# Recurrent block, gated MLP, convolution mixing and mixture of experts

A Trainium2 kernel in raw Bass, and a series of changes to it. Each change is traced through the code, then its result is given.

The kernel takes 16 sequences in four groups through a pipelined `step(gh, gt, gs)`: the head group runs the recurrent block and MLP, the tail group the convolution mixing, and a third group the shared expert and routing. Each engine has its own program, and explicit semaphores order them, with `Steps` counting increments per group. The tensor engine works in eight PSUM banks, `tb`, `mb` and `kb`, which the vector and scalar engines read out before they are written again. After the groups, Pool gathers rows for 32 pairs of experts through a ring, the experts run, and Pool scatters the results to DRAM. The last part sums six expert rows per token, split over the tensor, vector and Pool engines, and normalises each block.

## The inputs

The reference program's inputs, by name, type and shape:

~~~text
x: float32 [16, 128, 256]
ctx_2048: float32 [16, 128, 256]
L0_attn_norm1_w: float32 [256]
L0_attn_left_W: float32 [256, 256]
L0_attn_left_b: float32 [256]
L0_attn_right_W: float32 [256, 256]
L0_attn_right_b: float32 [256]
L0_attn_conv_w: float32 [4, 256]
L0_attn_conv_b: float32 [256]
L0_attn_ga_W: float32 [256, 256]
L0_attn_ga_b: float32 [256]
L0_attn_gx_W: float32 [256, 256]
L0_attn_gx_b: float32 [256]
L0_attn_a_param: float32 [256]
L0_attn_out_W: float32 [256, 256]
L0_attn_out_b: float32 [256]
L0_attn_norm2_w: float32 [256]
L0_attn_up1_W: float32 [256, 768]
L0_attn_up1_b: float32 [768]
L0_attn_up2_W: float32 [256, 768]
L0_attn_up2_b: float32 [768]
L0_attn_down_W: float32 [768, 256]
L0_attn_down_b: float32 [256]
L0_xattn_ssm_kernel: float32 [16, 256]
L0_xattn_D: float32 [16]
L0_ffn_gate_w: float32 [64, 256]
L0_ffn_w_gate: float32 [64, 256, 176]
L0_ffn_w_up: float32 [64, 256, 176]
L0_ffn_w_down: float32 [64, 176, 256]
L0_ffn_sh_gate: float32 [352, 256]
L0_ffn_sh_up: float32 [352, 256]
L0_ffn_sh_down: float32 [256, 352]
~~~

## The kernel

This version passes the check below. Parts that the changes do not touch are left out, as marked.

~~~python
from contextlib import ExitStack
import concourse.bass as bass
from concourse import mybir
F32 = mybir.dt.float32
I32 = mybir.dt.int32
ALU = mybir.AluOpType
ACT = mybir.ActivationFunctionType
AX = mybir.AxisListType
P = 128
B, S, D = 16, 128, 256
T = B * S
C = D // P
G = 4
NB = B // G
TG = NB * S
F = 768
FJ = F // P
HD = 8
HEADS = S // HD
CH = 2 * HEADS
CH_DVE = 22
PAIRS = HD * (HD + 1) // 2
PW = PAIRS * NB
E, FE, CAP, TOPK = 64, 176, 64, 6
FH = FE // 2
FS = 352
FSC = [128, 128, 96]
EP = E // 2
FA = 64
FB = FH - FA
RING = 8
DRING = 6
WRING = 17
W_X2, W_CONV = 8, 3
ROW = D + 2 * E
NY = T * TOPK
HALF = TOPK * D // 2
NBLK = T // P
KW = P - 1 + D
DVE_SUMS = (3, 7, 11, 15)
POOL_SUMS = (2, 9)
PE_SUMS = tuple(b for b in range(NBLK) if b not in DVE_SUMS + POOL_SUMS)
EPS_RMS, EPS_LN, LRU_C = 1e-8, 1e-5, 8.0
COLS = {}
# ... lines 45 to 47 left out
NCOLS = sum(n for _, n in COLS.values())
DOFF = [sum(HD - k for k in range(d)) for d in range(HD)]
class Steps:
    def __init__(self, sem, per):
        self.sem, self.per = sem, per
    def begin(self, g):
        self.base, self.n = self.per * g, 0
    def did(self, ins):
        ins.then_inc(self.sem, 1)
        self.n += 1
        return self.base + self.n
    def end(self):
        assert self.n == self.per, (self.n, self.per)
class Shared:
    pass
def build(nc, x, ctx_in, cols_in, outb_in, downb_in, d_in, kpad_in, wlr_in, wg_in, wo_in, wup_in, wdn_in,
# ... lines 64 to 69 left out
    v.rows_dram = nc.dram_tensor("rows_dram", (T + P, ROW), F32, kind="Internal").ap()
    v.taps_dram = nc.dram_tensor("taps_dram", (HEADS, KW), F32, kind="Internal").ap()
    v.y_dram = nc.dram_tensor("y_dram", (NY, D), F32, kind="Internal").ap()
    v.u_dram = nc.dram_tensor("u_dram", (T, D), F32, kind="Internal").ap()
    with ExitStack() as stack:
        def sb(name, shape, dt=F32):
            return stack.enter_context(nc.sbuf_tensor(name, shape, dt))
        def sem(name):
            return stack.enter_context(nc.semaphore(name))
        v.cols = sb("cols", [P, NCOLS])
        v.outb, v.downb = sb("outb", [P, D]), sb("downb", [P, D])
        v.d_sb = sb("d_sb", [HEADS, 1])
        v.ident = sb("ident", [P, P])
        v.zeros = sb("zeros", [P, HALF])
        v.table = sb("table", [P, 1])
        v.eps_rms, v.eps_ln, v.one = sb("eps_rms", [P, 1]), sb("eps_ln", [P, 1]), sb("one", [P, 1])
        v.lru = sb("lru", [P, 3, C])
        v.tnum = sb("tnum", [P, NB])
        v.trash = sb("trash", [P, 1])
        v.ybase = sb("ybase", [P, EP])
        v.rank = sb("rank", [P, EP])
        v.wsh = sb("wsh", [P, C, 2 * FS])
        v.wshd = sb("wshd", [P, len(FSC), D])
        v.wgate = sb("wgate", [P, C, E])
# ... lines 94 to 108 left out
        def take(n, region=None):
            v = (arena if region is None else region)[:, at[0]:at[0] + n]
            at[0] += n
            return v
# ... lines 113 to 193 left out
        v.tb = [stack.enter_context(nc.psum_tensor(f"tb{k}", [P, 512], F32)) for k in range(2)]
        v.mb = [stack.enter_context(nc.psum_tensor(f"mb{k}", [P, 512], F32)) for k in range(4)]
        v.kb = [stack.enter_context(nc.psum_tensor(f"kb{k}", [P, 512], F32)) for k in range(2)]
# ... lines 197 to 212 left out
def col(v, name, k, p=P):
    o, n = COLS[name]
    assert k < n
    return v.cols[0:p, o + k:o + k + 1]
def conv_bank(v, h, head):
    if head and h >= 12:
        return (v.tb[0], v.tb[1], v.kb[1], v.mb[0])[h - 12]
    return v.mb[h % 4]
def wait(e, sem, value):
    if not (isinstance(value, int) and value <= 0):
        e.wait_ge(sem, value)
def wait_apart(e, v, sem, value):
    if not isinstance(value, int):
        value = e.to_reg(value)
        e.wait_ge(v.s["consts_s"], 1)
    e.wait_ge(sem, value)
# ... lines 229 to 234 left out
def sync_program(nc, block, v):
    s = v.s
    @block.sync
    def _(e):
# ... lines 239 to 244 left out
        def load_ctx(g):
            if not (isinstance(g, int) and g == 0):
                wait_apart(e, v, s["kv_ready"], 4 * g)
            e.dma_start(v.ctxT[:], v.ctx_in[bass.ds(g, 1)].rearrange("o p c n -> (o p) c n")).then_inc(s["ctx_in_s"], 16)
# ... lines 249 to 252 left out
        e.dma_start(v.wlr, v.wlr_in).then_inc(s["w_lr"], 16)
        e.dma_start(v.outb[:], v.outb_in.to_broadcast((P, D))).then_inc(s["consts_in"], 16)
        e.dma_start(v.downb[:], v.downb_in.to_broadcast((P, D))).then_inc(s["consts_in"], 16)
        e.dma_start(v.wg, v.wg_in).then_inc(s["w_gates"], 16)
        e.dma_start(v.wo, v.wo_in).then_inc(s["w_out"], 16)
# ... lines 258 to 263 left out
        k = v.taps_dram[0:HEADS, 0:1]
        e.dma_start(v.hankel, bass.AP(k.tensor, k.offset, [[1, P], [KW, HEADS], [1, 2 * P]])).then_inc(s["tables"], 16)
        for dst, src in ((v.wgate[:], v.wgate_in), (v.wsh[:], v.wsh_in), (v.wshd[:], v.wshd_in)):
            e.dma_start(dst, src).then_inc(s["shw_in"], 16)
# ... lines 268 to 287 left out
        for p in range(2, 2 + W_X2):
            load_pair(p, v.ring[p], f"load{p}")
        e.wait_ge(s["conv_done"], HEADS * G)
        for p in range(2 + W_X2, 2 + W_X2 + W_CONV):
            load_pair(p, v.ring[p], f"load{p}")
# ... lines 293 to 301 left out
        for r in range(DRING):
            e.wait_ge(s[f"scat{r}"], 16 * len(range(r, EP, DRING)))
        for b in range(NBLK):
            e.dma_start(v.yin[b], v.y_dram[b * P * TOPK:(b + 1) * P * TOPK, :].rearrange("(s k) d -> s (k d)", k=TOPK)).then_inc(s[f"load{b}"], 16)
        for b in range(NBLK):
            e.wait_ge(s["f_s"], b + 1)
            e.dma_start(v.out[b], v.fin[:, b, :]).then_inc(s["out_s"], 16)
        e.wait_ge(s["out_s"], 16 * NBLK)
HDVE = 12
RDVE = 8
QSTEPS = 2 * HD - 1
QPART = 3
PDVE = 17
LAG = 4
def pool_program(nc, block, v):
    s = v.s
    psteps = Steps(s["qpool"], QSTEPS)
    @block.gpsimd
    def _(e):
# ... lines 321 to 323 left out
        e.affine_select(out=v.ident[:], in_=v.ident[:], compare_op=ALU.not_equal, fill=1.0, base=0,
                        pattern=[[-1, P]], channel_multiplier=1).then_inc(s["idn"], 1)
        e.memset(v.flip[:], 0.0).then_inc(s["flip_s"], 1)
        e.wait_ge(s["flip_s"], 1)
        e.affine_select(out=v.flip[:], in_=v.flip[:], compare_op=ALU.not_equal, fill=1.0, base=1 - P,
                        pattern=[[E, 2], [1, E]], channel_multiplier=1).then_inc(s["flip_s"], 1)
        e.iota(v.tnum[:], pattern=[[-S, NB]], base=4096, channel_multiplier=-1, allow_small_or_imprecise_dtypes=True)
        e.iota(v.trash[:], pattern=[[1, 1]], base=T, channel_multiplier=1,
               allow_small_or_imprecise_dtypes=True).then_inc(s["tnum_s"], 1)
        e.dma_start(v.rows_dram[T:T + P, :], v.zeros[:, 0:ROW]).then_inc(s["rows_out"], 16)
        e.wait_ge(s["consts_in"], 16 * 3)
        def products(gt, hb):
            wait(e, s["ctx_in_s"], 16 * gt + 16)
            wait(e, s["conv_done"], HEADS * gt + 4 * (hb - 1))
            cx = v.ctxT[:].rearrange("p c (h n) -> p c h n", h=HEADS)[:, :, 4 * hb:4 * hb + 4, :]
            for d in range(HD):
# ... lines 340 to 343 left out
        def step(gh, gt, gs):
            if gt is not None:
                if gh is not None:
                    wait(e, s["cvs"], 8 * gh + 8)
                products(gt, 2)
                products(gt, 3)
            if gs is not None:
                rows_out(gs)
            if gh is not None:
                wait(e, s["x_in"], 16 * gh + 16)
                if gt is not None:
                    wait(e, s["x1n_s"], 4 * gh)
                e.tensor_tensor(v.xo, v.xin, v.outb[:, None, :].to_broadcast((P, NB, D)), ALU.add)\
                    .then_inc(s["xo_s"], 1)
                if gt is not None:
                    wait(e, s["x2_s"], 4 * gh)
                e.tensor_tensor(v.xs, v.xin, v.downb[:, None, :].to_broadcast((P, NB, D)), ALU.add)\
                    .then_inc(s["xs_s"], 1)
                products(gh, 0)
                products(gh, 1)
                wait(e, s["x1_s"], 2 * gh + 2)
                wait(e, s["x1n_s"], 4 * gh + 4)
                wait(e, s["xs_s"], 2 * gh + 1)
                e.tensor_tensor(v.xs, v.xs, v.xo, ALU.add).then_inc(s["xs_s"], 1)
            if gt is not None:
                psteps.begin(gt)
                wait(e, s["conv_evac"], HEADS * gt + HEADS)
                wait(e, s["q_s"], 2 * gt + 2)
                for f in query_products(e, v, psteps, slice(CH_DVE, CH)):
                    f()
                psteps.end()
            if gs is not None:
                store_sums(gs)
        def rows_out(g):
            wait(e, s["rows_s"], g + 1)
            e.dma_start(v.rows_dram[bass.ds(g * TG, TG), :].rearrange("(b s) n -> s b n", s=S), v.rows[:])\
                .then_inc(s["rows_out"], 16)
        def store_sums(g):
            wait(e, s["sh_s"], 2 * g + 2)
            e.dma_start(v.u_dram.rearrange("(b s) d -> s b d", s=S)[:, bass.ds(g * NB, NB), :], v.us[:]).then_inc(s["sums_out"], 16)
        over_groups(e, step)
        def gather(p):
            r = p % RING
            if p >= RING:
                e.wait_ge(s["g_tr"], p - RING + 1)
                e.wait_ge(s["yi_s"], p - RING + 1)
                e.wait_ge(s["prob_s"], p - RING + 1)
            e.indirect_dma_start(out=v.xg[r], out_offset=None, in_=v.rows_dram[:, :],
                                 in_offset=bass.IndirectOffsetOnAxis(ap=v.idx_all[:, p:p + 1], axis=0))\
                .then_inc(s[f"gat{r}"], 16)
        def scatter(p):
            r = p % DRING
            e.wait_ge(s["dout_s"], p + 1)
            e.wait_ge(s["yi_s"], p + 1)
            e.indirect_dma_start(out=v.y_dram[:, :], out_offset=bass.IndirectOffsetOnAxis(ap=v.y_all[:, p:p + 1], axis=0),
                                 in_=v.dout[:, r, :], in_offset=None, bounds_check=NY - 1, oob_is_err=False)\
                .then_inc(s[f"scat{r}"], 16)
# ... lines 401 to 406 left out
        e.wait_ge(s["zero_out"], 16 * 16)
        for i in range(EP + LAG):
            if i + RING < EP:
                gather(i + RING)
            if i >= LAG:
                scatter(i - LAG)
        def added(ins):
            ins.then_inc(s["pool_f"], 1)
        for n, b in enumerate(POOL_SUMS):
            y, o = v.yin[b], block_sum(v, b)
            e.wait_ge(s[f"load{b}"], y_landed(b))
            e.wait_ge(s["u_in"], 16)
            added(e.tensor_tensor(y[:, 0:HALF], y[:, 0:HALF], y[:, HALF:2 * HALF], ALU.add))
            e.wait_ge(s["pool_f"], 3 * n + 1)
            added(e.tensor_tensor(y[:, 0:D], y[:, 0:D], y[:, D:2 * D], ALU.add))
            e.wait_ge(s["pool_f"], 3 * n + 2)
            added(e.tensor_tensor(o, y[:, 0:D], y[:, 2 * D:3 * D], ALU.add))
            e.wait_ge(s["pool_f"], 3 * n + 3)
            e.tensor_tensor(o, o, v.yu[:, b, :], ALU.add).then_inc(s["sum_pool"], 1)
def act_program(nc, block, v):
    s = v.s
    mb, kb = v.mb, v.kb
    @block.scalar
    def _(e):
# ... lines 431 to 447 left out
        def taps_turned(n0, banks):
            for n, bank in enumerate(banks):
                e.wait_ge(s["turned"], n0 + n + 1)
                e.activation(v.toep[:, 2 * (n0 + n):2 * (n0 + n) + 2, :], bank[:].rearrange("p (h n) -> p h n", h=2), ACT.Copy)\
                    .then_inc(s["toep_s"], 1)
        def step(gh, gt, gs):
            head, tail = gh is not None, gt is not None
            def conv_out(h):
                wait(e, s["conv_done"], HEADS * gt + h + 1)
                e.activation(v.ycv[:, :, h, :], conv_bank(v, h, head)[:, 0:C * PW].rearrange("p (c n) -> p c n", c=C), ACT.Copy)\
                    .then_inc(s["conv_evac"], 1)
            def mean_square(src, dst, name):
                for b in range(NB):
                    last = e.activation(v.xn[:, b, :], src[:, b, :], ACT.Square, accum_out=dst[:, b:b + 1])
                last.then_inc(s[name], 1)
# ... lines 463 to 481 left out
                    e.activation(v.rtv[:, c, :, 3:], mb[c][:].rearrange("p (b n) -> p b n", b=NB), ACT.Identity,
                                 bias=col(v, "right_b", c)).then_inc(s["right_s"], 1)
                for c in range(C):
                    wait(e, s["lr_done"], 4 * gh + C + c + 1)
                    e.activation(v.left[:, c, :], mb[C + c][:], ACT.Gelu, bias=col(v, "left_b", c)).then_inc(s["left_s"], 1)
            if tail:
                for h in range(8) if head else range(8, 12):
                    conv_out(h)
            if head:
                for k in range(2 * C):
                    wait(e, s["gates_done"], 4 * gh + k + 1)
                    e.activation(v.ri[:, k, :], v.mb[k][:], ACT.Sigmoid, bias=col(v, ("ga_b", "gx_b")[k // C], k % C))\
                        .then_inc(s["gate_s"], 1)
# ... lines 495 to 543 left out
            if tail:
                wait(e, s["logit_read"], gt + 1)
                e.activation(v.logit[:], v.logit[:], ACT.Exp).then_inc(s["exp_s"], 1)
        over_groups(e, step)
        for f in range(len(FSC)):
# ... lines 549 to 573 left out
        def deviation(b):
            e.wait_ge(s["aggr_s"], b + 1)
            e.activation(v.sdF[:, b:b + 1], v.mvF[:, b, 1:2], ACT.Sqrt, bias=v.eps_ln[:]).then_inc(s["fsd"], 1)
        def normalise(b):
            e.wait_ge(s["shF_s"], b + 1)
            e.activation(v.fin[:, b, :], block_sum(v, b), ACT.Identity, bias=v.shF[:, b:b + 1], scale=v.isF[:, b:b + 1])\
                .then_inc(s["f_s"], 1)
# ... lines 581 to 585 left out
def y_landed(b):
    return 64 * len(range(b, EP, WRING)) + 16
def block_sum(v, b):
    if b in DVE_SUMS + POOL_SUMS:
        return v.ysum[:, (DVE_SUMS + POOL_SUMS).index(b), :]
    return (v.tb + v.mb + v.kb)[PE_SUMS.index(b) % 8][:, 0:D]
def pe_program(nc, block, v):
# ... lines 593 to 595 left out
    def _(e):
        def transposes(src, k, done, banks=tb):
            for b in range(2):
                for c in range(C):
                    last = e.transpose(banks[k][:, (b * C + c) * P:(b * C + c + 1) * P], src[:, 2 * k + b, c * P:(c + 1) * P],
                                       v.ident[:])
            last.then_inc(s[done], 1)
        def dense(bank, w, n0, rhs, done):
            for c in range(C):
                last = e.matmul(bank, w[:, c, n0:n0 + P], rhs[:, c, :], start=(c == 0), stop=(c == C - 1))
            last.then_inc(s[done], 1)
        def keep_clock(bank, n):
            for _ in range(n):
                e.matmul(bank[:], v.ident[:], v.zeros[:, 0:512], start=True, stop=True)
        e.wait_ge(s["idn"], 3)
        keep_clock(mb[0], 8)
        NF = len(FSC)
        def shared_up(g, f, free):
            n, banks = FSC[f], ((mb[0], mb[1]), (mb[2], mb[3]), (kb[0], kb[1]))[f]
            for k in range(2):
                wait(e, *free[k])
                for c in range(C):
                    last = e.matmul(banks[k][0:n, :], v.wsh[:, c, k * FS + f * P:k * FS + f * P + n],
                                    v.x3T[:, c, :], start=(c == 0), stop=(c == C - 1))
                last.then_inc(s["shu_done"], 1)
        def shared_down(g, banks):
            for k in banks:
                for b in range(2):
                    for f, n in enumerate(FSC):
                        t0 = (2 * k + b) * S
                        last = e.matmul(kb[k][:, b * D:(b + 1) * D], v.shh[0:n, f, t0:t0 + S], v.wshd[0:n, f, :],
                                        start=(f == 0), stop=(f == NF - 1))
                last.then_inc(s["shd_done"], 1)
        def votes_by_expert(g):
            for b in range(NB):
                last = e.transpose(kb[0][0:E, b * S:(b + 1) * S], v.votes[:, b, :], v.ident[:])
            last.then_inc(s["vote_tr"], 1)
        def turn_taps(n0, banks):
            for n, bank in enumerate(banks):
                e.matmul(bank[:], v.flip[:], v.hankel[:, 2 * (n0 + n):2 * (n0 + n) + 2, :], start=True, stop=True).then_inc(s["turned"], 1)
        def step(gh, gt, gs):
            head, tail = gh is not None, gt is not None
            def conv(h):
                if h % 4 == 0:
                    wait(e, s["kv_ready"], 4 * gt + h // 4 + 1)
                o = conv_bank(v, h, head)
                k = v.kv[:, h // 4 % 2, :, h % 4, :]
                e.matmul(o[:, 0:PW], v.toep[:, h, 0:P], k[:, 0, :], start=True, stop=True)
                e.matmul(o[:, PW:2 * PW], v.toep[:, h, P:2 * P], k[:, 0, :], start=True, stop=False)
                e.matmul(o[:, PW:2 * PW], v.toep[:, h, 0:P], k[:, 1, :], start=False, stop=True)\
                    .then_inc(s["conv_done"], 1)
            def features(g):
                wait(e, s["xn_s"], 4 * g + 4)
                for k in range(2):
                    transposes(v.xn, k, "x_tr", mb)
# ... lines 651 to 657 left out
            if tail:
                e.wait_ge(s["toep_s"], HEADS // 2)
                for h in range(4):
                    if head:
                        wait(e, s["right_s"] if h < 2 else s["left_s"], 2 * gh + h % 2 + 1)
                    conv(h)
                for h in range(4, 8):
                    wait(e, s["conv_evac"], HEADS * gt + h - 3)
                    conv(h)
                wait(e, s["x2_s"], 4 * gt + 4)
                wait(e, s["x3T_s"], 2 * gt)
                wait(e, s["logit_read"], gt)
                for k in range(2):
                    transposes(v.x2, k, "x2_tr")
                if not head:
                    for h in range(8, 12):
                        wait(e, s["conv_evac"], HEADS * gt + h - 3)
                        conv(h)
            if head:
                wait(e, s["cvs"], 8 * gh + 8)
                e.wait_ge(s["w_gates"], 16)
                for k in range(4):
                    if tail:
                        wait(e, s["conv_evac"], HEADS * gt + 5 + k)
                    else:
                        wait(e, s["right_s"] if k < 2 else s["left_s"], 2 * gh + k % 2 + 1)
                    dense(mb[k][:], v.wg, k * P, v.cv, "gates_done")
            if head and tail:
                for h in range(8, 12):
                    wait(e, s["gate_s"], 4 * gh + h - 7)
                    conv(h)
                wait(e, s["y_s"], 2 * gh)
            if gs is not None:
                if not head:
                    wait(e, s["y_s"], 2 * gt + 2)
                wait(e, s["dve_r"], RDVE * gt)
                votes_by_expert(gs)
            if head and tail:
                wait(e, s["q_s"], 2 * gt + 2)
                for h in range(12, 15):
                    conv(h)
                wait(e, s["conv_evac"], HEADS * gt + 9)
                conv(15)
            elif tail:
                for h in range(12, 16):
                    wait(e, s["conv_evac"], HEADS * gt + h - 3)
                    conv(h)
            if gs is not None:
                for f in range(2):
                    banks_free = (16, 10, 11, 12) if head else (13, 14, 15, 16)
                    shared_up(gs, f, [(s["conv_evac"], HEADS * gt + banks_free[2 * f + k]) for k in range(2)])
            if head:
                if gs is None:
                    if tail:
                        wait(e, s["conv_evac"], HEADS * gt + HEADS)
                        keep_clock(mb[3], 5)
                    else:
                        e.wait_ge(s["flip_s"], 2)
                        e.wait_ge(s["tables"], 16)
                        turn_taps(0, (kb[0], kb[1], tb[0], tb[1]))
                        wait(e, s["gate_s"], 4 * gh + 4)
                        turn_taps(4, mb)
                        e.wait_ge(s["toep_s"], 2)
                wait(e, s["lr_s"], C * gh + C)
                e.wait_ge(s["w_out"], 16)
                if gs is not None:
                    wait(e, s["voteT_s"], gs + 1)
                elif tail:
                    wait(e, s["y_s"], 2 * gh)
                for k in range(2):
                    for b in range(2):
# ... lines 729 to 732 left out
                    last.then_inc(s["out_done"], 1)
                if gs is not None:
                    wait(e, s["x1_s"], 2 * gh + 2)
                    shared_up(gs, 2, [(s["shg_s"], NF * gs + 2), (s["shh_s"], NF * gs + 2)])
                if tail:
                    wait(e, s["q_s"], 2 * gt + 2)
                wait(e, s["x1n_s"], 4 * gh + 4)
                e.wait_ge(s["toep_s"], 4)
                for k in range(2):
                    transposes(v.xn, k, "x1_tr")
                wait(e, s["x1T_s"], 4 * gh + 4)
                e.wait_ge(s["w_up"], 16)
                for j in range(FJ):
                    if j == 4 and gs is not None:
                        wait(e, s["shh_s"], NF * gs + NF)
                        shared_down(gs, [0, 1])
                    for k in range(2):
                        i = 2 * j + k
                        if i < 4 and gs is not None:
                            wait(e, s["shg_s"] if k == 0 else s["shh_s"], NF * gs + j + 1)
                        elif i < 4 and tail:
                            wait(e, s["conv_evac"], HEADS * gt + 13 + i)
                        elif i < 4:
                            wait(e, s["toep_s"], HEADS // 4 + i + 1)
                        else:
                            wait(e, s["gelu_s"] if k == 0 else s["h_s"], FJ * gh + j - 1)
                        dense(mb[i % 4][:], v.wup, k * F + j * P, v.xT, "up_done")
            elif gs is not None:
# ... lines 761 to 764 left out
            def down(blocks, done):
                for k, b in blocks:
                    for j in range(FJ):
                        t0 = (2 * k + b) * S
                        last = e.matmul(kb[k][:, b * D:(b + 1) * D], v.mlp[:, j, t0:t0 + S], v.wdn[:, j, :],
                                        start=(j == 0), stop=(j == FJ - 1))
                if done:
                    last.then_inc(s["down_done"], 1)
            if head:
                wait(e, s["h_s"], FJ * gh + FJ)
                e.wait_ge(s["w_down"], 16)
                if gs is not None:
                    wait(e, s["sh_s"], 2 * gs + 2)
                down([(0, 0)], False)
            if tail:
                wait(e, s["qstep"], QSTEPS * gt + QSTEPS)
                wait(e, s["qpool"], QSTEPS * gt + QSTEPS)
                if not head:
                    wait(e, s["q_s"], 2 * gt + 2)
                for k in range(2):
                    for b in range(2):
                        for c in range(C):
                            last = e.transpose(tb[k][:, (b * C + c) * P:(b * C + c + 1) * P],
                                               v.acc[:, c].rearrange("p h (i b) -> p (h i) b", b=NB)[:, :, 2 * k + b],
                                               v.ident[:])
                    last.then_inc(s["o_tr"], 1)
# ... lines 791 to 814 left out
        e.wait_ge(s["sh_s"], 2 * (G - 1))
        e.wait_ge(s["dve_r"], RDVE * G)
        votes_by_expert(G - 1)
        shared_up(G - 1, 1, [(s["x3T_s"], 2 * G)] * 2)
        shared_up(G - 1, 2, [(s["voteT_s"], G)] * 2)
        e.wait_ge(s["shh_s"], NF * G)
        shared_down(G - 1, [0])
        e.wait_ge(s["pick_s"], PDVE * (G - 1) + 17)
        e.transpose(tb[0][:, 0:E], v.firstd[:].rearrange("p k n -> p (k n)"), v.ident[0:E, 0:E]).then_inc(s["pickT_s"], 1)
        shared_down(G - 1, [1])
        e.wait_ge(s["idx_s"], 2)
        e.wait_ge(s["sh_s"], 2 * G)
        e.wait_ge(s["shh_s"], NF * G)
        def place_rows(p):
# ... lines 829 to 845 left out
        def hidden_turned(p):
            e.wait_ge(s["he_s"], p + 1)
            if p >= 2:
                e.wait_ge(s["heT_s"], p - 1)
            for f, n in enumerate((2 * FA, 4 * FB)):
                last = e.transpose(mb[2 + p % 2][0:n, f * P:(f + 1) * P], v.he[:, p % 2, 2 * FA * f:2 * FA * f + n], v.ident[:])
            last.then_inc(s["ht_done"], 1)
        def down(p):
            wd = v.ring[p % WRING][1]
            e.wait_ge(s["heT_s"], p + 1)
            if p >= 2:
                e.wait_ge(s["dout_s"], p - 1)
            for x in range(2):
                e.matmul(kb[p % 2][x * CAP:(x + 1) * CAP, 0:D], v.heT[:, p % 2, 0, x * CAP:(x + 1) * CAP], wd[:, x, :],
                         start=True, stop=False)
            last = e.matmul(kb[p % 2][:, 0:D], v.heT[0:4 * FB, p % 2, 1, :], wd[0:4 * FB, 2, :], start=False, stop=True)
            last.then_inc(s["dn_done"], 1)
        for i in range(EP + 3):
# ... lines 864 to 866 left out
                gate_up(i - 1)
            if i >= 3:
                down(i - 3)
            if 2 <= i <= EP + 1:
                hidden_turned(i - 2)
        e.wait_ge(s["dout_s"], EP)
        for n, b in enumerate(PE_SUMS):
            if n >= 8:
                e.wait_ge(s["f_s"], PE_SUMS[n - 8] + 1)
            e.wait_ge(s[f"load{b}"], y_landed(b))
            e.wait_ge(s["u_in"], 16)
            e.matmul(block_sum(v, b), v.ident[:], v.yu[:, b, :], start=True, stop=False)
            for k in range(TOPK):
                last = e.matmul(block_sum(v, b), v.ident[:], v.yin[b][:, k * D:(k + 1) * D], start=False, stop=(k == TOPK - 1))
            last.then_inc(s["sum_pe"], 1)
def query_products(e, v, steps, part):
    n_part = part.stop - part.start
    WIDE = HD * NB
    y = v.ycv.rearrange("p c h n -> p (c h) n")[:, part]
    q = v.q.rearrange("p c h n -> p (c h) n")[:, part]
    acc = v.acc.rearrange("p c h n -> p (c h) n")[:, part]
    tmp = v.tmp[:, :, part]
    def pair_of(ap, at, step, n):
        return bass.AP(ap.tensor, ap.offset + at, [list(ap.ap[0]), [step, 2], list(ap.ap[-2]), [1, n]])
    def both(d, low):
        n = (HD - d) * NB
        lo = tmp[:, low]
        hop = (CH * WIDE) * (1 - 2 * low)
        yd = y[:, :, DOFF[d] * NB:DOFF[d] * NB + n]
        wait(e, steps.sem, steps.base + steps.n)
        steps.did(e.tensor_tensor(pair_of(lo, d * NB, hop - d * NB, n), pair_of(q, 0, d * NB, n), pair_of(yd, 0, 0, n), ALU.mult))
    def diagonal():
        steps.did(e.tensor_tensor(acc, q, y[:, :, 0:WIDE], ALU.mult))
    def middle():
        d = HD // 2
        n = d * NB
        yd = y[:, :, DOFF[d] * NB:DOFF[d] * NB + n]
        wait(e, steps.sem, steps.base + steps.n)
        steps.did(e.tensor_tensor(pair_of(tmp[:, 0], n, -n, n), pair_of(q, 0, n, n), pair_of(yd, 0, 0, n), ALU.mult))
    def add(t, behind):
        wait(e, steps.sem, steps.base + steps.n - behind)
        steps.did(e.tensor_tensor(acc, acc, tmp[:, t], ALU.add))
    parts = [diagonal]
    for d in range(1, HD // 2):
        parts += [lambda d=d: both(d, 1), lambda d=d: both(HD - d, 0), lambda: add(0, 0), lambda: add(1, 0)]
    parts += [middle, lambda: add(0, 0)]
    assert len(parts) == QSTEPS
    return parts
def dve_program(nc, block, v):
# ... lines 916 to 919 left out
    NF = len(FSC)
    @block.vector
    def _(e):
# ... lines 923 to 934 left out
        e.wait_ge(s["taps_in"], 32)
        e.tensor_tensor(v.taps[:, P - 1:P], v.taps[:, P - 1:P], v.d_sb[:], ALU.add).then_inc(s["taps_s"], 1)
        def norm_apply(dst, src, inv, done):
            for b in range(NB):
                e.tensor_scalar(dst[:, b, :], src[:, b, :], inv[:, b:b + 1], None, ALU.mult).then_inc(s[done], 1)
        def feature_copy(k, name, done, banks=tb):
            for c in range(C):
                e.tensor_scalar(v.xT[:, c, k * 2 * S:(k + 1) * 2 * S].rearrange("p (b s) -> p b s", b=2),
                                banks[k][:].rearrange("p (b c s) -> p b c s", b=2, c=C)[:, :, c, :],
                                col(v, name, c), None, ALU.mult).then_inc(s[done], 1)
        def votes_in(g):
            psteps.begin(g)
            wait(e, s["vote_tr"], g + 1)
            e.tensor_copy(v.cand[:, CAP:], kb[0][0:E, :]).then_inc(s["voteT_s"], 1)
            wait_apart(e, v, s["voteT_s"], g + 1)
        def rounds(a, b):
            for k in range(a, b):
                m = v.first[:, 8 * k:8 * k + 8]
                if k:
                    wait_apart(e, v, psteps.sem, psteps.base + psteps.n)
                n = psteps.did(e.max(m, v.cand[:]))
                wait_apart(e, v, psteps.sem, n)
                n = psteps.did(e.match_replace(v.cand[:], m, v.cand[:], 0.0))
        def keep_first():
            wait(e, psteps.sem, psteps.base + psteps.n)
            psteps.did(e.tensor_copy(v.cand[:, 0:CAP], v.first[:]))
            psteps.end()
        def shared_rows(g, f):
            n, bank = FSC[f], (mb[1], mb[3], kb[1])[f]
            wait(e, s["shg_s"], NF * g + f + 1)
            wait(e, s["shu_done"], (NF * g + f) * 2 + 2)
            e.tensor_tensor(v.shh[0:n, f, :], bank[0:n, :], v.sgl[0:n, f % 2, :], ALU.mult).then_inc(s["shh_s"], 1)
        def shared_sums(g):
            wait(e, s["sums_out"], 16 * g)
            for k in range(2):
                wait(e, s["shd_done"], 2 * g + k + 1)
                e.tensor_tensor(v.us[:, 2 * k:2 * k + 2, :], kb[k][:].rearrange("p (b n) -> p b n", b=2),
                                v.rows[:, 2 * k:2 * k + 2, 0:D], ALU.add).then_inc(s["sh_s"], 1)
        def top_six(g):
            r, sem_r = rsteps, rsteps.sem
            wait(e, s["exp_s"], g + 1)
            n = r.did(e.tensor_reduce(v.sm, v.logit[:], AX.X, ALU.add))
            wait(e, sem_r, n)
            n = r.did(e.reciprocal(v.sm, v.sm))
            wait(e, sem_r, n)
            pv = v.pp[:, :, 2:]
            n = r.did(e.tensor_tensor(pv, v.logit[:], v.sm[:, :, None].to_broadcast((P, NB, E)), ALU.mult))
            wait_apart(e, v, sem_r, n)
            for b in range(NB):
                last = e.max(v.m8[:, b, :], v.pp[:, b, :])
            n = r.did(last)
            e.tensor_copy(v.rows[:, :, D:D + E], pv)
            wait_apart(e, v, sem_r, n)
            for b in range(NB):
                last = e.match_replace(v.pr[:, b, :], v.m8[:, b, :], v.pp[:, b, :], -1.0)
            n = r.did(last)
            wait(e, sem_r, n)
            e.tensor_scalar(v.mask, v.pr[:, :, 2:], 0.0, None, ALU.is_lt).then_inc(s["rows_s"], 1)
            wait(e, s["rows_s"], g + 1)
            n = r.did(e.tensor_tensor(v.votes[:], v.mask,
                                      v.tnum[:, :, None].to_broadcast((P, NB, E)), ALU.mult))
            wait(e, sem_r, n)
            r.did(e.tensor_scalar(v.tnum[:], v.tnum[:], float(-TG), None, ALU.add))
            r.end()
        def step(gh, gt, gs):
            head, tail = gh is not None, gt is not None
            def norm_one(g):
                wait(e, s["rms1_s"], g + 1)
                e.reciprocal(v.inv1, v.rms1).then_inc(s["inv1_s"], 1)
                wait(e, s["inv1_s"], g + 1)
                norm_apply(v.xn, v.xin, v.inv1, "xn_s")
            def features(g):
                for k in range(2):
                    wait(e, s["x_tr"], 2 * g + k + 1)
                    feature_copy(k, "norm1", "xT_s", mb)
# ... lines 1010 to 1013 left out
            if tail:
# ... lines 1015 to 1017 left out
                for b in range(NB):
                    e.tensor_scalar(v.x2[:, b, :], v.xs[:, b, :], v.mv[:, 0, b, 0:1], v.isA[:, b:b + 1],
                                    ALU.subtract, ALU.mult).then_inc(s["x2_s"], 1)
            if head:
                if not tail:
                    e.wait_ge(s["consts_in"], 16 * 3)
                    features(0)
                    e.wait_ge(s["lru_s"], 4)
                    e.tensor_tensor(v.lru[:, 0], v.lru[:, 0], v.lru[:, 2], ALU.add).then_inc(s["lru_s"], 1)
                    e.wait_ge(s["lru_s"], 5)
                    e.tensor_scalar(v.lru[:, 1], v.lru[:, 0], -LRU_C, None, ALU.mult)
                    e.tensor_scalar(v.lru[:, 0], v.lru[:, 0], LRU_C, None, ALU.mult).then_inc(s["lru_s"], 1)
            if gs is not None and not head:
                top_six(gs)
            if head:
# ... lines 1033 to 1037 left out
                for k in range(1, 4):
                    for c in range(C):
                        o = v.cv[:, c, :].rearrange("p (b n) -> p b n", b=NB)
                        wait(e, s["cvs"], 8 * gh + 2 * k - 1 + c)
                        e.scalar_tensor_tensor(out=o, in0=v.rtv[:, c, :, k:k + S], scalar=col(v, "conv_w", C * k + c),
                                               in1=o, op0=ALU.mult, op1=ALU.add).then_inc(s["cvs"], 1)
            if tail:
                for k in range(2):
                    wait(e, s["x2_tr"], 2 * gt + k + 1)
                    e.tensor_copy(v.q.rearrange("p c h (i b) -> p b c (h i)", b=NB)[:, 2 * k:2 * k + 2],
                                  tb[k][:].rearrange("p (b c s) -> p b c s", b=2, c=C)).then_inc(s["q_s"], 1)
            if gs is not None:
                if head:
                    top_six(gs)
                else:
                    votes_in(gs)
                    rounds(0, 4)
            if head:
                a, i = v.ri[:, 0:2, :], v.ri[:, 2:4, :]
                wait(e, s["gate_s"], 4 * gh + 4)
                wait(e, s["gates_done"], 4 * gh + 4)
                wait(e, s["cvs"], 8 * gh + 8)
                hsteps.did(e.tensor_tensor(i, i, v.cv, ALU.mult))
                if gs is not None:
                    votes_in(gs)
                    rounds(0, 2)
                for c in range(C):
                    wait(e, s["act_a"], 2 * gh + c + 1)
                    n = hsteps.did(e.tensor_tensor(v.hs[:, c, :], a[:, c, :], a[:, c, :], ALU.mult))
                    wait(e, hsteps.sem, n)
                    wait(e, s["th_s"], 2 * gh + c + 1)
                    hsteps.did(e.scalar_tensor_tensor(out=v.th[:, c, :], in0=v.hs[:, c, :], scalar=1.0, in1=v.th[:, c, :],
                                                      op0=ALU.add, op1=ALU.mult))
                hsteps.did(e.memset(v.ri[:, 0:2, :].rearrange("p c (b s) -> p (c b) s", b=NB)[:, :, 0:1], 0.0))
                for c in range(C):
# ... lines 1073 to 1076 left out
                    wait(e, hsteps.sem, n)
                    wait(e, s["left_s"], 2 * gh + c + 1)
                    e.tensor_tensor(v.left[:, c, :], v.left[:, c, :], v.hs[:, c, :], ALU.mult).then_inc(s["lr_s"], 1)
            if gs is not None and head:
                shared_rows(gs, 0)
                shared_rows(gs, 1)
                rounds(2, 3)
            if head:
                for k in range(2):
                    wait(e, s["out_done"], 2 * gh + k + 1)
                    wait(e, s["xo_s"], gh + 1)
                    e.tensor_tensor(v.xo[:, 2 * k:2 * k + 2, :], kb[k][:].rearrange("p (b n) -> p b n", b=2),
                                    v.xo[:, 2 * k:2 * k + 2, :], ALU.add).then_inc(s["x1_s"], 1)
                if gs is not None:
                    rounds(3, 4)
                wait(e, s["rms2_s"], gh + 1)
                n = hsteps.did(e.reciprocal(v.inv2, v.rms2))
                wait(e, hsteps.sem, n)
                norm_apply(v.xn, v.xo, v.inv2, "x1n_s")
                for k in range(2):
                    wait(e, s["x1_tr"], 2 * gh + k + 1)
                    feature_copy(k, "norm2", "x1T_s")
                if gs is not None:
                    rounds(4, 6)
            if tail:
                qsteps.begin(gt)
                parts = query_products(e, v, qsteps, slice(0, CH_DVE))
                wait(e, s["conv_evac"], HEADS * gt + HEADS)
                wait(e, s["q_s"], 2 * gt + 2)
            else:
                parts = []
            if head:
                for j in range(FJ):
# ... lines 1110 to 1115 left out
                    e.scalar_tensor_tensor(out=v.mlp[:, j, :], in0=mb[(2 * j + 1) % 4][:], scalar=col(v, "up2_b", j),
                                           in1=v.gl[:, j % 2, :], op0=ALU.add, op1=ALU.mult).then_inc(s["h_s"], 1)
                    for f in parts[QPART * j:QPART * j + QPART]:
                        f()
# ... lines 1120 to 1132 left out
            if tail:
                qsteps.end()
                rsteps.begin(gt)
                for k in range(2):
                    wait(e, s["o_tr"], 2 * gt + k + 1)
                    e.tensor_tensor(v.u[:, 2 * k:2 * k + 2, :], tb[k][:].rearrange("p (b n) -> p b n", b=2),
                                    v.x2[:, 2 * k:2 * k + 2, :], ALU.add).then_inc(s["u_s"], 1)
                wait(e, s["u_s"], 2 * gt + 2)
                for b in range(NB):
# ... lines 1142 to 1151 left out
                for b in range(NB):
                    e.tensor_scalar(v.rows[:, b, 0:D], v.u[:, b, :], v.mv[:, 1, b, 0:1], v.isB[:, b:b + 1],
                                    ALU.subtract, ALU.mult).then_inc(s["x3_s"], 1)
            def residual(k):
                wait(e, s["down_done"], 2 * gh + k + 1)
                wait(e, s["xs_s"], 2 * gh + 2)
                e.tensor_tensor(v.xs[:, 2 * k:2 * k + 2, :], kb[k][:].rearrange("p (b n) -> p b n", b=2),
                                v.xs[:, 2 * k:2 * k + 2, :], ALU.add).then_inc(s["y_s"], 1)
                wait(e, s["y_s"], 2 * gh + k + 1)
                for b in range(2 * k, 2 * k + 2):
                    last = e.bn_stats(v.bn[:, 0, b, :], v.xs[:, b, :])
# ... lines 1163 to 1220 left out
    def places(p):
        e.wait_ge(s["ybase_s"], 1)
        e.wait_ge(s["rank_s"], p + 1)
        e.tensor_tensor(v.y_all[:, p:p + 1], v.ybase[:, p:p + 1], v.rank[:, p:p + 1], ALU.add).then_inc(s["yi_s"], 1)
# ... lines 1225 to 1266 left out
    def spread(b):
        e.wait_ge(s["stats_s"], b + 1)
        e.bn_aggr(v.mvF[:, b, :], v.bnF[:, b, :]).then_inc(s["aggr_s"], 1)
    def scales(b):
        e.wait_ge(s["fsd"], b + 1)
        e.reciprocal(v.isF[:, b:b + 1], v.sdF[:, b:b + 1]).then_inc(s["isF_s"], 1)
    def shifts(b):
        e.wait_ge(s["isF_s"], b + 1)
        e.scalar_tensor_tensor(out=v.shF[:, b:b + 1], in0=v.mvF[:, b, 0:1], scalar=-1.0, in1=v.isF[:, b:b + 1],
                               op0=ALU.mult, op1=ALU.mult).then_inc(s["shF_s"], 1)
# ... lines 1277 to 1285 left out
def _by_chunk(np_, a):
    return np_.ascontiguousarray(a.reshape(-1, P, a.shape[-1]).transpose(1, 0, 2))
def kernel(**inputs):
# ... lines 1289 to 1320 left out
    for name, w in arrays.items():
        w = _np.ascontiguousarray(w)
        feeds[f"in_{name}_dram"] = w
        args.append(nc.dram_tensor(f"in_{name}_dram", w.shape, _mybir.dt.from_np(w.dtype), kind="ExternalInput").ap())
    args.append(nc.dram_tensor("out_0_dram", (B, S, D), F32, kind="ExternalOutput").ap())
# ... lines 1326 to 1329 left out
~~~

## The check

Each version is built for the chip and then run in the instruction-level simulator with its race detector on. The run must end, and the outputs must be finite and agree with the reference within bounds. A version can fail by a data race (a PSUM bank conflict among them), a semaphore race, a deadlock, NaN or inf, wrong values, a read of memory that it has not written, or a refusal by the build. The simulator fills memory that was never written with NaN and refuses most reads of bytes that still belong to an earlier tile.

## Change 1, to the kernel above

This one passes the check and is taken as given; some later changes start from it.

~~~diff
--- before.py
+++ after.py
@@ -365,7 +365,7 @@
                 wait(e, s["x1n_s"], 4 * gh + 4)
                 wait(e, s["xs_s"], 2 * gh + 1)
                 e.tensor_tensor(v.xs, v.xs, v.xo, ALU.add).then_inc(s["xs_s"], 1)
-            if gt is not None:
+            if gt is not None and gh is not None:
                 psteps.begin(gt)
                 wait(e, s["conv_evac"], HEADS * gt + HEADS)
                 wait(e, s["q_s"], 2 * gt + 2)
@@ -485,6 +485,11 @@
                     wait(e, s["lr_done"], 4 * gh + C + c + 1)
                     e.activation(v.left[:, c, :], mb[C + c][:], ACT.Gelu, bias=col(v, "left_b", c)).then_inc(s["left_s"], 1)
             if tail:
+                if not head:
+                    for k in range(2):
+                        wait(e, s["x2_tr"], 2 * gt + k + 1)
+                        e.activation(v.q.rearrange("p c h (i b) -> p b c (h i)", b=NB)[:, 2 * k:2 * k + 2],
+                                     v.tb[k][:].rearrange("p (b c s) -> p b c s", b=2, c=C), ACT.Copy).then_inc(s["q_s"], 1)
                 for h in range(8) if head else range(8, 12):
                     conv_out(h)
             if head:
@@ -674,6 +679,8 @@
                         wait(e, s["conv_evac"], HEADS * gt + h - 3)
                         conv(h)
             if head:
+                if not tail:
+                    keep_clock(kb[0], 3)
                 wait(e, s["cvs"], 8 * gh + 8)
                 e.wait_ge(s["w_gates"], 16)
                 for k in range(4):
@@ -687,18 +694,17 @@
                     wait(e, s["gate_s"], 4 * gh + h - 7)
                     conv(h)
                 wait(e, s["y_s"], 2 * gh)
+                wait(e, s["q_s"], 2 * gt + 2)
+                for h in range(12, 15):
+                    conv(h)
+                wait(e, s["conv_evac"], HEADS * gt + 9)
+                conv(15)
             if gs is not None:
                 if not head:
                     wait(e, s["y_s"], 2 * gt + 2)
                 wait(e, s["dve_r"], RDVE * gt)
                 votes_by_expert(gs)
-            if head and tail:
-                wait(e, s["q_s"], 2 * gt + 2)
-                for h in range(12, 15):
-                    conv(h)
-                wait(e, s["conv_evac"], HEADS * gt + 9)
-                conv(15)
-            elif tail:
+            if tail and not head:
                 for h in range(12, 16):
                     wait(e, s["conv_evac"], HEADS * gt + h - 3)
                     conv(h)
@@ -710,7 +716,7 @@
                 if gs is None:
                     if tail:
                         wait(e, s["conv_evac"], HEADS * gt + HEADS)
-                        keep_clock(mb[3], 5)
+                        keep_clock(mb[3], 8)
                     else:
                         e.wait_ge(s["flip_s"], 2)
                         e.wait_ge(s["tables"], 16)
@@ -718,6 +724,7 @@
                         wait(e, s["gate_s"], 4 * gh + 4)
                         turn_taps(4, mb)
                         e.wait_ge(s["toep_s"], 2)
+                        keep_clock(kb[0], 4)
                 wait(e, s["lr_s"], C * gh + C)
                 e.wait_ge(s["w_out"], 16)
                 if gs is not None:
@@ -736,8 +743,10 @@
                     shared_up(gs, 2, [(s["shg_s"], NF * gs + 2), (s["shh_s"], NF * gs + 2)])
                 if tail:
                     wait(e, s["q_s"], 2 * gt + 2)
+                e.wait_ge(s["toep_s"], 4)
+                if gs is None:
+                    keep_clock(tb[0], 4)
                 wait(e, s["x1n_s"], 4 * gh + 4)
-                e.wait_ge(s["toep_s"], 4)
                 for k in range(2):
                     transposes(v.xn, k, "x1_tr")
                 wait(e, s["x1T_s"], 4 * gh + 4)
@@ -771,16 +780,19 @@
                 if done:
                     last.then_inc(s["down_done"], 1)
             if head:
+                keep_clock(tb[0], 2 if gs is None else 1)
                 wait(e, s["h_s"], FJ * gh + FJ)
                 e.wait_ge(s["w_down"], 16)
                 if gs is not None:
                     wait(e, s["sh_s"], 2 * gs + 2)
                 down([(0, 0)], False)
             if tail:
-                wait(e, s["qstep"], QSTEPS * gt + QSTEPS)
-                wait(e, s["qpool"], QSTEPS * gt + QSTEPS)
                 if not head:
                     wait(e, s["q_s"], 2 * gt + 2)
+                    keep_clock(mb[0], 4)
+                wait(e, s["qstep"], QSTEPS * gt + QSTEPS)
+                if head:
+                    wait(e, s["qpool"], QSTEPS * gt + QSTEPS)
                 for k in range(2):
                     for b in range(2):
                         for c in range(C):
@@ -819,6 +831,7 @@
         shared_up(G - 1, 2, [(s["voteT_s"], G)] * 2)
         e.wait_ge(s["shh_s"], NF * G)
         shared_down(G - 1, [0])
+        keep_clock(mb[0], 4)
         e.wait_ge(s["pick_s"], PDVE * (G - 1) + 17)
         e.transpose(tb[0][:, 0:E], v.firstd[:].rearrange("p k n -> p (k n)"), v.ident[0:E, 0:E]).then_inc(s["pickT_s"], 1)
         shared_down(G - 1, [1])
@@ -870,6 +883,7 @@
             if 2 <= i <= EP + 1:
                 hidden_turned(i - 2)
         e.wait_ge(s["dout_s"], EP)
+        keep_clock(tb[0], 7)
         for n, b in enumerate(PE_SUMS):
             if n >= 8:
                 e.wait_ge(s["f_s"], PE_SUMS[n - 8] + 1)
@@ -1041,7 +1055,7 @@
                         wait(e, s["cvs"], 8 * gh + 2 * k - 1 + c)
                         e.scalar_tensor_tensor(out=o, in0=v.rtv[:, c, :, k:k + S], scalar=col(v, "conv_w", C * k + c),
                                                in1=o, op0=ALU.mult, op1=ALU.add).then_inc(s["cvs"], 1)
-            if tail:
+            if tail and head:
                 for k in range(2):
                     wait(e, s["x2_tr"], 2 * gt + k + 1)
                     e.tensor_copy(v.q.rearrange("p c h (i b) -> p b c (h i)", b=NB)[:, 2 * k:2 * k + 2],
@@ -1100,7 +1114,7 @@
                     rounds(4, 6)
             if tail:
                 qsteps.begin(gt)
-                parts = query_products(e, v, qsteps, slice(0, CH_DVE))
+                parts = query_products(e, v, qsteps, slice(0, CH_DVE if head else CH))
                 wait(e, s["conv_evac"], HEADS * gt + HEADS)
                 wait(e, s["q_s"], 2 * gt + 2)
             else:
~~~

## Change 2, on top of change 1

~~~diff
--- before.py
+++ after.py
@@ -743,10 +743,8 @@
                     shared_up(gs, 2, [(s["shg_s"], NF * gs + 2), (s["shh_s"], NF * gs + 2)])
                 if tail:
                     wait(e, s["q_s"], 2 * gt + 2)
+                wait(e, s["x1n_s"], 4 * gh + 4)
                 e.wait_ge(s["toep_s"], 4)
-                if gs is None:
-                    keep_clock(tb[0], 4)
-                wait(e, s["x1n_s"], 4 * gh + 4)
                 for k in range(2):
                     transposes(v.xn, k, "x1_tr")
                 wait(e, s["x1T_s"], 4 * gh + 4)
@@ -780,7 +778,6 @@
                 if done:
                     last.then_inc(s["down_done"], 1)
             if head:
-                keep_clock(tb[0], 2 if gs is None else 1)
                 wait(e, s["h_s"], FJ * gh + FJ)
                 e.wait_ge(s["w_down"], 16)
                 if gs is not None:
~~~

The change removes the `keep_clock` matmuls into `tb[0]` before the `x1_tr` transposes and before the `h_s` wait, and swaps the waits on `x1n_s` and `toep_s`. Two things are to be checked: whether the `x1_tr` transposes still write `tb` only after its earlier readers finish, and whether any later reader or accumulation relies on what the removed matmuls left in `tb[0]`.

`transposes(v.xn, k, "x1_tr")` writes `tb[0]` and `tb[1]`. In the first step these hold the third and fourth turned taps, whose reads bring `toep_s` to 4. In a step with a tail they held the x2 transposes, whose two `v.q` copies bring `q_s` to `2 * gt + 2`, and then convolutions 12 and 13. Those were evacuated under `conv_evac` at `HEADS * gt + HEADS` when `gs is None`, or under the 16 in `banks_free` that the first `shared_up` waits for. All these waits remain, and both swapped waits still stand before the first transpose. The banks are free when written.

The removed matmuls have `start=True, stop=True` and no `then_inc`, so no count changes. Each `x1_tr`, `x2_tr` or `o_tr` pass addresses `(b * C + c) * P` for four blocks of 128, all 512 columns of a bank. `tb[1]` goes through the same loops and no printed line gives it to `keep_clock`, in a version that passes. Contents left in `tb[0]` therefore do not enter any of these transposes.

Verdict: it passes the check.

Result: the version passed the check.

## Change 3, on top of change 1

This one passes the check and is taken as given; a later change starts from it.

~~~diff
--- before.py
+++ after.py
@@ -410,6 +410,9 @@
                 gather(i + RING)
             if i >= LAG:
                 scatter(i - LAG)
+            wait(e, s["pool_f"], i)
+            e.memset(v.pp[:], 2.0).then_inc(s["pool_f"], 1)
+        paused = EP + LAG
         def added(ins):
             ins.then_inc(s["pool_f"], 1)
         for n, b in enumerate(POOL_SUMS):
@@ -417,11 +420,11 @@
             e.wait_ge(s[f"load{b}"], y_landed(b))
             e.wait_ge(s["u_in"], 16)
             added(e.tensor_tensor(y[:, 0:HALF], y[:, 0:HALF], y[:, HALF:2 * HALF], ALU.add))
-            e.wait_ge(s["pool_f"], 3 * n + 1)
+            e.wait_ge(s["pool_f"], paused + 3 * n + 1)
             added(e.tensor_tensor(y[:, 0:D], y[:, 0:D], y[:, D:2 * D], ALU.add))
-            e.wait_ge(s["pool_f"], 3 * n + 2)
+            e.wait_ge(s["pool_f"], paused + 3 * n + 2)
             added(e.tensor_tensor(o, y[:, 0:D], y[:, 2 * D:3 * D], ALU.add))
-            e.wait_ge(s["pool_f"], 3 * n + 3)
+            e.wait_ge(s["pool_f"], paused + 3 * n + 3)
             e.tensor_tensor(o, o, v.yu[:, b, :], ALU.add).then_inc(s["sum_pool"], 1)
 def act_program(nc, block, v):
     s = v.s
~~~

## Change 4, on top of change 1

~~~diff
--- before.py
+++ after.py
@@ -410,6 +410,9 @@
                 gather(i + RING)
             if i >= LAG:
                 scatter(i - LAG)
+            wait(e, s["pool_f"], i)
+            e.memset(v.pp[:], 2.0).then_inc(s["pool_f"], 1)
+        paused = EP + LAG
         def added(ins):
             ins.then_inc(s["pool_f"], 1)
         for n, b in enumerate(POOL_SUMS):
~~~

The change adds to each pass of the gather and scatter loop a memset of `v.pp` that waits on and increments `pool_f`, defines `paused`, and leaves the block-sum waits as printed. Two things are to be checked: whether the waits on `pool_f` for `3 * n + 1` to `3 * n + 3` order each addition after the previous one, and whether `v.pp` is free during that loop.

The loop makes `EP + LAG` = 36 memsets, each raising `pool_f` by one. The last is issued only after `wait(e, s["pool_f"], 35)`, so `pool_f` is at least 35 before any block sum begins. `paused` is set to 36 but enters no wait. For `n = 0` the first addition writes `y[:, 0:HALF]`, 768 columns. The second waits for `pool_f` at `3 * n + 1` = 1, already met, and reads `y[:, 0:D]` and `y[:, D:2 * D]`, columns 0 to 511 of that output. Nothing orders this read after that write. The waits for 2 and 3, and for 4 to 6 with `n = 1`, are passed in the same way.

The GPSIMD Engine Reference of the Trainium skill ties stale reads to partitions another core wrote, and here each core reads its own; the race detector nevertheless requires a wait that covers the write.

The memsets themselves are chained, pass `i` waiting for the `i` before it. Whether `v.pp` is free does not matter to the conflict, which lies in `y`.

Verdict: it fails with a data race.

Result: the version failed with a data race.

~~~text
RaceCondition: Single-core race (core 0)
READ(arena) without proper synchronization with prior op WRITE(arena) which is Pool instruction #307, but this READ is only synchronized with Pool instructions through #304.
Prior Instruction I-1035 :  PL TensorTensor wait:S[u_in]>=16 out=[dt.float32@arena_set+3072:[[33560, 128], [1, 768]]] in=[dt.float32@arena_set+3072:[[33560, 128], [1, 768]], dt.float32@arena_set+3840:[[33560, 128], [1, 768]]] op=AluOpType.add  update:S[pool_f]++1
Current Instruction I-1037 :  PL TensorTensor wait:S[pool_f]>=1 out=[dt.float32@arena_set+3072:[[33560, 128], [1, 256]]] in=[dt.float32@arena_set+3072:[[33560, 128], [1, 256]], dt.float32@arena_set+3328:[[33560, 128], [1, 256]]] op=AluOpType.add  update:S[pool_f]++1
~~~

## Change 5, on top of change 3

~~~diff
--- before.py
+++ after.py
@@ -697,17 +697,18 @@
                     wait(e, s["gate_s"], 4 * gh + h - 7)
                     conv(h)
                 wait(e, s["y_s"], 2 * gh)
+            if gs is not None:
+                if not head:
+                    wait(e, s["y_s"], 2 * gt + 2)
+                wait(e, s["dve_r"], RDVE * gt)
+                votes_by_expert(gs)
+            if head and tail:
                 wait(e, s["q_s"], 2 * gt + 2)
                 for h in range(12, 15):
                     conv(h)
                 wait(e, s["conv_evac"], HEADS * gt + 9)
                 conv(15)
-            if gs is not None:
-                if not head:
-                    wait(e, s["y_s"], 2 * gt + 2)
-                wait(e, s["dve_r"], RDVE * gt)
-                votes_by_expert(gs)
-            if tail and not head:
+            elif tail:
                 for h in range(12, 16):
                     wait(e, s["conv_evac"], HEADS * gt + h - 3)
                     conv(h)
~~~

The change moves `votes_by_expert` and its waits back ahead of convolutions 12 to 15 in steps with both a head and a tail. Two things are to be checked: whether `dve_r` can reach `RDVE * gt` without the vector engine needing those convolutions, and whether `kb[0]` and the banks `conv_bank` returns for heads 12 to 15 are free when written in the new order.

`top_six` closes with `r.end()`, which asserts that all `RDVE` = 8 increments were made, so after group `g` the count `dve_r` stands at `8 * (g + 1)`. The closing `votes_by_expert(G - 1)` behind `RDVE * G` shows the same pairing: votes of one group need that group's eight. In a step with a head the vector engine calls `top_six(gs)` after its `v.q` copies. Those need `x2_tr`, which the tensor engine issues before the gates. `top_six` itself waits for `exp_s`, raised in the step where that group was the tail; its other waits are on the vector engine's own counts, and none is on `conv_done` or `conv_evac`. The wait for all sixteen evacuations stands later, after `qsteps.begin(gt)`. So `dve_r` arrives without convolutions 12 to 15.

`votes_by_expert` writes `kb[0]`. `wait(e, s["y_s"], 2 * gh)` stays ahead and covers the residual reads of both `kb` banks. `conv_bank` returns `tb[0]`, `tb[1]`, `kb[1]` and `mb[0]`, none of them `kb[0]`. `q_s` frees `tb`, `y_s` frees `kb[1]`, and `conv_evac` at `HEADS * gt + 9` frees `mb[0]`. The output matmuls wait for `voteT_s` before reusing `kb[0]`.

Verdict: it passes the check.

Result: the version passed the check.
